# A change to a kernel

A Trainium2 kernel in Tile for eight cores. Each change is traced through the code before it is run; then its result is given, and at the end why.

## The inputs

From the reference program:

~~~python
kernel_name = 'mk_decoder_postln_d1_seqx_r4_e13aba'
~~~

The reference program's inputs, by name, type and shape, before any split over the cores:

~~~text
x: bfloat16 [32, 112, 256]
ctx_1024: bfloat16 [32, 375, 256]
L0_attn_Wq: bfloat16 [256, 256]
L0_attn_bq: bfloat16 [256]
L0_attn_Wk: bfloat16 [256, 256]
L0_attn_bk: bfloat16 [256]
L0_attn_Wv: bfloat16 [256, 256]
L0_attn_bv: bfloat16 [256]
L0_attn_Wo: bfloat16 [256, 256]
L0_attn_bo: bfloat16 [256]
L0_xattn_Wq: bfloat16 [256, 256]
L0_xattn_bq: bfloat16 [256]
L0_xattn_Wk: bfloat16 [256, 256]
L0_xattn_bk: bfloat16 [256]
L0_xattn_Wv: bfloat16 [256, 256]
L0_xattn_bv: bfloat16 [256]
L0_xattn_Wo: bfloat16 [256, 256]
L0_xattn_bo: bfloat16 [256]
L0_ffn_w_gate: bfloat16 [768, 256]
L0_ffn_w_up: bfloat16 [768, 256]
L0_ffn_w_down: bfloat16 [256, 768]
~~~

## The kernel

This version passes the check below. Parts that the changes do not touch are left out, as marked.

~~~python
import numpy as np
import ml_dtypes
from concourse import mybir
import concourse.bass as bass
F32 = mybir.dt.float32
BF = mybir.dt.bfloat16
I16 = mybir.dt.int16
AF = mybir.ActivationFunctionType
OP = mybir.AluOpType
AX = mybir.AxisListType
GROUPS = [list(range(8))]
ALL8 = ("core_a", "core_b", "hbm")
NB, L, S, D, H, DI = 4, 112, 375, 256, 16, 768
ST = 3
SP = S // ST
QMAX = 32767.0
def input_shard_spec():
    return {
        "x": (ALL8, None, None),
        "ctx_1024": (ALL8, None, None),
        "L0_ffn_w_gate": (ALL8, None),
        "L0_ffn_w_up": (ALL8, None),
        "L0_ffn_w_down": (None, ALL8),
    }
# ... lines 25 to 44 left out
ZFOLD = ["PDP", "DPD", "PDP", "PDX"]
ORDER = """
# ... lines 47 to 64 left out
class Plan:
    def __init__(self):
        self.tasks = {}
    def add(self, name, eng, dur, fn, **_):
        assert name not in self.tasks
        self.tasks[name] = (eng if isinstance(eng, str) else next(iter(eng)), fn)
    def emit(self):
        done = set()
        for word in ORDER.split():
            name, _, e = word.partition(":")
            eng, fn = self.tasks[name]
            fn({"A": "ACT", "D": "DVE", "P": "POOL", "": eng}[e])
            done.add(name)
        assert done == set(self.tasks)
def kernel(tc, ins, outs):
# ... lines 80 to 85 left out
    w_loc = nc.dram_tensor("ffn_gu_loc", [128, 384], BF)
    w_all = nc.dram_tensor("ffn_gu_all", [8, 128, 384], BF)
    d_loc = nc.dram_tensor("ffn_d_loc", [96, 256], BF)
    d_all = nc.dram_tensor("ffn_d_all", [8, 96, 256], BF)
    from contextlib import ExitStack
    with ExitStack() as es:
        cp = es.enter_context(tc.tile_pool(name="cp", bufs=1))
        wk = es.enter_context(tc.tile_pool(name="wk", bufs=2))
        sm = es.enter_context(tc.tile_pool(name="sm", bufs=8))
        as_ = ExitStack()
        ap = as_.enter_context(tc.tile_pool(name="ap", bufs=1))
        aw = as_.enter_context(tc.tile_pool(name="aw", bufs=2))
        U32 = mybir.dt.uint32
        junk = ap.tile([128, 512], BF, name="junk")
        nc.vector.memset(junk[:].bitcast(U32), 0)
        wpad = ap.tile([128, 2, 2, H, 32], BF, name="wpad")
        nc.gpsimd.memset(wpad[:].rearrange("p a k h e -> p (a k h) e")[:, :, 16:32].bitcast(U32), 0)
        bqrow = ap.tile([1, H, 32], BF, name="bqrow")
        nc.vector.memset(bqrow[:], 1.0)
        vs = ap.tile([L, NB, H, 17], BF, name="vs")
        nc.gpsimd.memset(vs[:].rearrange("p b h d -> p (b h) d")[:, :, 16:17], 1.0)
        vcd = ap.tile([SP, NB, ST, 8, 3, 16], BF, name="vcd")
        nc.gpsimd.memset(vcd[:].rearrange("p b t a c d -> p (b t a) c d")[:, :, 1].bitcast(U32), 0)
        neghalf = cp.tile([128, 1], F32, name="neghalf")
        nc.gpsimd.memset(neghalf[:], -0.5)
        fw = ap.tile([128, 704], BF, name="fw")
        nc.gpsimd.memset(fw[:].bitcast(U32), 0)
        xs = cp.tile([L + 1, NB, D], BF, name="xs")
        nc.sync.dma_start(out=xs[:L], in_=g("x").rearrange("b p c -> p b c"))
        identb_t = cp.tile([128, 128], BF, name="identb")
        nc.scalar.dma_start(out=identb_t[:], in_=c1_d[:])
        identb = identb_t[:]
        def wload(eng, name):
            t = cp.tile([128, 2, D], BF, name="w_" + name)
            eng.dma_start(out=t[:], in_=g(name).rearrange("(k p) n -> p k n", p=128))
            return t
# ... lines 122 to 124 left out
        c2 = cp.tile([128, 4 * L + L + 2], BF, name="c2")
# ... lines 126 to 130 left out
        ctxs = ap.tile([SP, NB, ST, D], BF, name="ctxs")
        def ctx_load(b):
            nc.sync.dma_start(out=ctxs[:, b], in_=g("ctx_1024")[b].rearrange("(p t) c -> p t c", t=ST))
        ctx_load(0)
        wk_c = wload(nc.sync, "L0_xattn_Wk")
        brow = cp.tile([128, 2, D], BF, name="brow")
# ... lines 137 to 139 left out
        bcol16 = cp.tile([128, 2], BF, name="bcol16")
# ... lines 141 to 148 left out
        x1 = cp.tile([L + 1, NB, D], BF, name="x1")
# ... lines 150 to 153 left out
        identf_t = cp.tile([128, 128], F32, name="identf")
        nc.gpsimd.tensor_copy(identf_t[:], identb)
        identf = identf_t[:]
        bqp = cp.tile([128, 4], F32, name="bqp")
        bcol = cp.tile([128, 2], F32, name="bcol")
        xT = ap.tile([128, 2, NB * L], BF, name="xT")
        ctxT = ap.tile([128, 2, NB, ST, SP], BF, name="ctxT")
        qT = ap.tile([128, 4, NB * L], BF, name="qT")
        kT = ap.tile([128, 4, NB * L], BF, name="kT")
        kcT = ap.tile([128, 2, NB, ST, SP], BF, name="kcT")
        vc = ap.tile([SP, NB, ST, D], BF, name="vc")
        rzs = ap.tile([L, NB, H], F32, name="rzs")
        zc = ap.tile([SP, NB, ST, 2, 4, 2], F32, name="zc")
        x2 = cp.tile([L, NB, D], F32, name="x2")
        x2m = cp.tile([L, NB], F32, name="x2m")
        x2T = cp.tile([128, 2, NB * L], F32, name="x2T")
        wg = cp.tile([128, 4, 8, 96], BF, name="wg")
        wd = cp.tile([128, 6, D], BF, name="wd")
        ps1 = ExitStack()
        pmm = ps1.enter_context(tc.tile_pool(name="pmm", bufs=4, space=bass.MemoryType.PSUM))
        psc = ps1.enter_context(tc.tile_pool(name="psc", bufs=2, space=bass.MemoryType.PSUM))
        def mm_tile(shape, dt=F32):
            return pmm.tile(shape, dt, name="mm", tag="mm")
        def warm(n, src, pool_tile):
            for _ in range(n):
                nc.tensor.matmul(pool_tile[:, :512], src[:, 0:128], src[:, 0:512], start=True, stop=True)
        ones_c = cp.tile([1, 1], BF, name="ones_c")
        nc.vector.memset(ones_c[:], 1.0)
        dummy = cp.tile([1, 1], F32, name="dummy")
        nc.scalar.activation(dummy[:], ones_c[:], AF.Exp)
        PLAN = Plan()
        add = PLAN.add
        P_ = {}
        W_ = {}
        def mm(tok, shape, dt=F32):
            P_[tok] = mm_tile(shape, dt)
            return P_[tok]
        def copy(e, dst, src_):
            if e == "ACT":
                nc.scalar.copy(dst, src_)
            else:
                nc.vector.tensor_copy(dst, src_)
        mmul = nc.tensor.matmul
        def t_warm(e):
            warm(5, junk, mm("warm", [128, 512]))
# ... lines 199 to 201 left out
        def f(e):
            p = mm("bqc", [128, 4])
            for m in range(4):
                mmul(p[:, m:m + 1], bqrow[:, m * 4:(m + 1) * 4].rearrange("p h e -> p (h e)"), ones_c[:], start=True, stop=True)
# ... lines 206 to 208 left out
            def f(e, k=k):
                tp = mm(f"xt{k}", [128, NB * L], BF)
                for b in range(NB):
                    nc.tensor.transpose(tp[:, b * L:(b + 1) * L], xs[:L, b, k * 128:(k + 1) * 128], identb[:L, :L])
# ... lines 213 to 215 left out
            add(f"wpad{i}", "DVE", 202, lambda e, i=i, w=w: nc.vector.tensor_copy(wpad[:, i, :, :, 0:16], w[:].rearrange("p k (h d) -> p k h d", h=H)), at=3700)
        add("bcol", "DVE", 70, lambda e: nc.vector.tensor_copy(bcol[:], bcol16[:]), at=6000)
        for m in range(4):
            for i, nm in enumerate("qk"):
                def f(e, m=m, i=i, nm=nm):
                    p = mm(f"p{nm}{m}", [128, NB, L])
                    for k in range(2):
                        mmul(p[:].rearrange("p b j -> p (b j)"), wpad[:, i, k].rearrange("p h e -> p (h e)")[:, m * 128:(m + 1) * 128], xT[:, k], start=k == 0, stop=k == 1)
                add(f"p{nm}{m}", "PE", 380, f, deps=["xT0", "xT1", f"wpad{i}"], alloc=("mm", f"p{nm}{m}"), at=5150)
            add(f"qT{m}", "ACT", 518, lambda e, m=m: nc.scalar.activation(qT[:, m], P_[f"pq{m}"][:].rearrange("p b j -> p (b j)"), AF.Identity, bias=bqp[:, m:m + 1], scale=1.0), deps=["bqp"], uses=[f"pq{m}"])
            add(f"kT{m}", "DVE", 535, lambda e, m=m: nc.vector.tensor_tensor(kT[:, m].rearrange("p (b j) -> p b j", b=NB), P_[f"pk{m}"][:], kb[:, m].unsqueeze(1).to_broadcast([128, NB, L]), OP.add), uses=[f"pk{m}"])
        def vsl(t, h):
            v = t.rearrange("p a c d -> p a (c d)")
            return v[:, h // 2, 16 * (h % 2):16 * (h % 2) + 32]
        sp16 = lambda a: a.rearrange("p (h d) -> p h d", h=H)
        sp4 = lambda a: a.rearrange("p (a c d) -> p a c d", a=8, c=2)
        def add_ln(pre, py_tok, b, dst, deps_dst):
            def f1(e):
                W_[pre + "st"] = sm.tile([L, 6], F32, name="st")
                nc.vector.bn_stats(W_[pre + "st"][:], P_[py_tok][:])
            def f2(e):
                W_[pre + "ag"] = sm.tile([L, 2], F32, name="ag")
                nc.vector.bn_aggr(W_[pre + "ag"][:], W_[pre + "st"][:])
            def f3(e):
                W_[pre + "ve"] = sm.tile([L, 1], F32, name="ve")
                nc.vector.tensor_scalar(W_[pre + "ve"][:], W_[pre + "ag"][:, 1:2], 1e-5, None, OP.add)
            def f4(e):
                W_[pre + "rs"] = sm.tile([L, 1], F32, name="rs")
                nc.gpsimd.tensor_tensor(W_[pre + "rs"][:], W_[pre + "ve"][:], neghalf[:L], OP.pow)
            def f5(e):
                nc.vector.tensor_scalar(dst, P_[py_tok][:], W_[pre + "ag"][:, 0:1], W_[pre + "rs"][:], OP.subtract, OP.mult)
# ... lines 247 to 253 left out
        for b in range(NB):
            bs = slice(b * L, (b + 1) * L)
            def f(e, b=b, bs=bs):
                pv = mm(f"pv{b}", [L, D])
                for k in range(2):
                    mmul(pv[:], xT[:, k, bs], wv_s[:, k], start=k == 0, stop=k == 1)
            add(f"pv{b}", "PE", 220, f, deps=["xT0", "xT1"], alloc=("mm", f"pv{b}"), at=6500)
            add(f"vs{b}", "DVE", 335, lambda e, b=b: nc.vector.tensor_tensor(vs[:, b, :, 0:16], sp16(P_[f"pv{b}"][:]), sp16(brow[:L, 0]), OP.add), uses=[f"pv{b}"], at=6500)
            for gp in range(2):
                def f(e, b=b, gp=gp, bs=bs):
                    sp = psc.tile([128, 2, 512], F32, name="sc", tag="sc")
                    P_[f"ss{b}{gp}"] = sp
                    for m in range(4):
                        for gg in range(2):
                            r = 32 * (gp * 2 + gg)
                            mmul(sp[:L, gg, m * L:(m + 1) * L], kT[r:r + 32, m, bs], qT[r:r + 32, m, bs], start=True, stop=True)
                def fe(e, b=b, gp=gp):
                    if b not in e_s:
                        e_s[b] = ap.tile([L, 4, 4, L], BF, name=f"e_s{b}")
                    nc.scalar.activation(e_s[b][:, gp * 2:gp * 2 + 2].rearrange("p g m q -> p g (m q)"), P_[f"ss{b}{gp}"][:L, :, :4 * L], AF.Exp, scale=0.25)
                add(f"ss{b}{gp}", "PE", 240, f, mode="r32", deps=[f"qT{m}" for m in range(4)] + [f"kT{m}" for m in range(4)], alloc=("sc", f"ss{b}{gp}"))
                add(f"se{b}{gp}", "ACT", 798, fe, uses=[f"ss{b}{gp}"])
            def f(e, b=b):
                uz = mm(f"uz{b}", [L, H, 17])
                for h in range(H):
                    mmul(uz[:, h], e_s[b][:, h % 4, h // 4], vs[:, b, h], start=True, stop=True)
            add(f"uz{b}", "PE", 1000, f, deps=[f"se{b}0", f"se{b}1", f"vs{b}"], alloc=("mm", f"uz{b}"))
            add(f"rs{b}", "DVE", 169, lambda e, b=b: nc.vector.reciprocal(rzs[:, b], P_[f"uz{b}"][:, :, 16]), uses=[f"uz{b}"])
            def f(e, b=b):
                W_[f"an{b}"] = aw.tile([L, H, 16], BF, name="an", bufs=4)
                nc.vector.tensor_tensor(W_[f"an{b}"][:], P_[f"uz{b}"][:, :, 0:16], rzs[:, b].unsqueeze(2).to_broadcast([L, H, 16]), OP.mult)
            add(f"an{b}", "DVE", 330, f, deps=[f"rs{b}"], uses=[f"uz{b}"])
            def f(e, b=b):
                tp = mm(f"at_{b}", [128, 2, L], BF)
                an = W_[f"an{b}"][:].rearrange("p h d -> p (h d)")
                for k in range(2):
                    nc.tensor.transpose(tp[:, k], an[:, k * 128:(k + 1) * 128], identb[:L, :L])
            add(f"at_{b}", "PE", 110, f, deps=[f"an{b}"], alloc=("mm", f"at_{b}"))
            def f(e, b=b):
                W_[f"at{b}"] = aw.tile([128, 2, L], BF, name="at", bufs=4)
                copy(e, W_[f"at{b}"][:], P_[f"at_{b}"][:])
            add(f"at{b}", {"DVE": 181, "ACT": 260}, 0, f, uses=[f"at_{b}"])
            def f(e, b=b):
                py = mm(f"py{b}", [L, D])
                for k in range(2):
                    mmul(py[:], W_[f"at{b}"][:, k], wo_s[:, k], start=k == 0, stop=False)
                mmul(py[:], ia[:L + 1], xs[:, b], start=False, stop=True)
            add(f"py{b}", "PE", 330, f, deps=[f"at{b}"], alloc=("mm", f"py{b}"))
            add_ln(f"s{b}", f"py{b}", b, x1[:L, b], [])
            def f(e, b=b):
                tp = mm(f"x1t{b}", [128, 2, L], BF)
                for k in range(2):
                    nc.tensor.transpose(tp[:, k], x1[:L, b, k * 128:(k + 1) * 128], identb[:L, :L])
            add(f"x1t{b}", "PE", 110, f, deps=[f"s{b}ln"], alloc=("mm", f"x1t{b}"))
            def f(e, b=b):
                W_[f"x1T{b}"] = aw.tile([128, 2, L], BF, name="x1T", bufs=4)
                copy(e, W_[f"x1T{b}"][:], P_[f"x1t{b}"][:])
            add(f"x1T{b}", {"DVE": 181, "ACT": 260}, 0, f, uses=[f"x1t{b}"])
            def f(e, b=b):
                pq = mm(f"pc{b}", [128, 2, L])
                for m in range(2):
                    for k in range(2):
                        mmul(pq[:, m], wq_c[:, k, m * 128:(m + 1) * 128], W_[f"x1T{b}"][:, k], start=k == 0, stop=k == 1)
            add(f"pc{b}", "PE", 200, f, deps=[f"x1T{b}"], alloc=("mm", f"pc{b}"))
            def f(e, b=b):
                q = ap.tile([128, 2, 2, L], BF, name=f"qc{b}")
                nc.vector.tensor_tensor(q[:], P_[f"pc{b}"][:].unsqueeze(2).to_broadcast([128, 2, 2, L]), mask.unsqueeze(1).unsqueeze(3).to_broadcast([128, 2, 2, L]), OP.mult)
                qc[b] = q
# ... lines 322 to 324 left out
                def f(e, b=b, k=k):
                    tp = mm(f"ct{b}{k}", [128, ST, 128], BF)
                    for t in range(ST):
                        nc.tensor.transpose(tp[:, t, :SP], ctxs[:, b, t, k * 128:(k + 1) * 128], identb[:SP, :SP])
# ... lines 329 to 331 left out
                def f(e, b=b, m=m):
                    pk = mm(f"ck{b}{m}", [128, ST * SP])
                    for k in range(2):
                        mmul(pk[:], wk_c[:, k, m * 128:(m + 1) * 128], ctxT[:, k, b].rearrange("p t s -> p (t s)"), start=k == 0, stop=k == 1)
                def fk(e, b=b, m=m):
                    dst, src_ = kcT[:, m, b].rearrange("p t s -> p (t s)"), P_[f"ck{b}{m}"][:]
                    if e == "ACT":
                        nc.scalar.activation(dst, src_, AF.Identity, bias=bcol[:, m:m + 1], scale=1.0)
                    else:
                        nc.vector.tensor_scalar(dst, src_, bcol[:, m:m + 1], None, OP.add)
# ... lines 342 to 344 left out
                def f(e, b=b, t=t):
                    pv = mm(f"cv{b}{t}", [SP, D])
                    for k in range(2):
                        mmul(pv[:], ctxT[:, k, b, t], wv_c[:, k], start=k == 0, stop=k == 1)
                add(f"cv{b}{t}", "PE", 220, f, deps=[f"cT{b}0", f"cT{b}1"], alloc=("mm", f"cv{b}{t}"))
                add(f"vc{b}{t}", "DVE", 335, lambda e, b=b, t=t: nc.vector.tensor_tensor(vc[:, b, t], P_[f"cv{b}{t}"][:], brow[:SP, 1], OP.add), uses=[f"cv{b}{t}"])
            for t in range(ST):
                for gp in range(2):
                    def f(e, b=b, t=t, gp=gp):
                        sp = psc.tile([128, 2, 512], F32, name="sc", tag="sc")
                        P_[f"cs{b}{t}{gp}"] = sp
                        for m in range(2):
                            for gg in range(2):
                                r = 32 * (gp * 2 + gg)
                                mmul(sp[:SP, gg, m * 2 * L:(m + 1) * 2 * L], kcT[r:r + 32, m, b, t], qc[b][r:r + 32, m].rearrange("p a l -> p (a l)"), start=True, stop=True)
                    def fe(e, b=b, t=t, gp=gp):
                        if b not in e_c:
                            e_c[b] = ap.tile([SP, ST, 4, 2, 2, L], BF, name=f"e_c{b}")
                        nc.scalar.activation(e_c[b][:, t, gp * 2:gp * 2 + 2].rearrange("p g m a l -> p g (m a l)"), P_[f"cs{b}{t}{gp}"][:SP, :, :4 * L], AF.Exp, scale=0.25)
# ... lines 364 to 368 left out
                def f(e, b=b, t=t):
                    W_[f"zf{b}{t}"] = aw.tile([SP, H, 56], BF, name="zf", bufs=4)
                    ev = e_c[b][:, t].rearrange("p g m a l -> p (g m a) l")
                    (nc.gpsimd if e == "POOL" else nc.vector).tensor_tensor(W_[f"zf{b}{t}"][:], ev[:, :, 0:56], ev[:, :, 56:112], OP.add)
                if hv:
                    add(f"zf{b}{t}", {"POOL": 1829} if zm == "P" else {"DVE": 535}, 0, f, deps=[f"ce{b}{t}0", f"ce{b}{t}1"])
                def f(e, b=b, t=t, nj=nj):
                    pz = mm(f"cz{b}{t}", [128, H, 14])
                    ev = W_[f"zf{b}{t}"][:] if nj == 4 else e_c[b][:, t].rearrange("p g m a l -> p (g m a) l")
                    for c in range(nj):
                        mmul(pz[:], identb[:SP, :], ev[:, :, c * 14:(c + 1) * 14], start=c == 0, stop=c == nj - 1)
                add(f"cz{b}{t}", "PE", 120 * nj, f, deps=[f"zf{b}{t}"] if hv else [f"ce{b}{t}0", f"ce{b}{t}1"], alloc=("mm", f"cz{b}{t}"))
                def f(e, b=b, t=t):
                    nc.vector.tensor_reduce(zc[:, b, t].rearrange("p m g a -> p g m a"), P_[f"cz{b}{t}"][:SP].rearrange("p (g m a) j -> p g m a j", g=4, m=2), AX.X, OP.add)
                add(f"zr{b}{t}", "DVE", 298, f, uses=[f"cz{b}{t}"])
                def f(e, b=b, t=t):
                    W_[f"rz{b}{t}"] = aw.tile([SP, H], F32, name="rzc", bufs=12)
                    nc.vector.reciprocal(W_[f"rz{b}{t}"][:], zc[:, b, t].rearrange("p m g a -> p (m g a)"))
                add(f"rz{b}{t}", "DVE", 169, f, deps=[f"zr{b}{t}"])
                def f(e, b=b, t=t):
                    r4 = W_[f"rz{b}{t}"][:].rearrange("p (a c) -> p a c", c=2).unsqueeze(3).to_broadcast([SP, 8, 2, 16])
                    ins = (nc.gpsimd if e == "POOL" else nc.vector).tensor_tensor(vcd[:, b, t, :, 0:3:2, :], vc[:, b, t].rearrange("p (a c d) -> p a c d", a=8, c=2), r4, OP.mult)
                    if e == "POOL":
                        last_pool[0] = ins.ins
                add(f"vd{b}{t}", {"POOL": 569, "DVE": 330}, 0, f, deps=[f"rz{b}{t}", f"vc{b}{t}"])
            def av(u, m, t, b=b):
                for gg in range(4):
                    for p2 in range(2):
                        mmul(u[32 * gg:32 * gg + 32], vsl(vcd[:, b, t], m * 8 + gg * 2 + p2), e_c[b][:, t, gg, m, p2], start=t == 0 and p2 == 0, stop=t == 2 and p2 == 1, tile_position=(0, 32 * gg))
            if b < NB - 1:
                def f(e, b=b, av=av):
                    u = mm(f"cu{b}", [128, 2, L])
                    for m in range(2):
                        for gg in range(4):
                            for i, (t, p2) in enumerate((t, p2) for t in range(ST) for p2 in range(2)):
                                mmul(u[32 * gg:32 * gg + 32, m], vsl(vcd[:, b, t], m * 8 + gg * 2 + p2), e_c[b][:, t, gg, m, p2], start=i == 0, stop=i == 5, tile_position=(0, 32 * gg))
# ... lines 405 to 410 left out
                        def f(e, b=b, t=t, m=m, av=av):
                            if t == 0:
                                mm(f"cu{b}{m}", [128, L])
                            av(P_[f"cu{b}{m}"], m, t)
# ... lines 415 to 417 left out
            def f(e, b=b):
                W_[f"ca{b}"] = aw.tile([128, 2, L], BF, name="atc", bufs=4)
                if b < NB - 1:
                    copy(e, W_[f"ca{b}"][:], P_[f"cu{b}"][:])
                else:
                    nc.vector.tensor_copy(W_[f"ca{b}"][:, 0], P_[f"cu{b}0"][:])
                    nc.vector.tensor_copy(W_[f"ca{b}"][:, 1], P_[f"cu{b}1"][:])
            add(f"ca{b}", {"DVE": 181, "ACT": 260} if b < NB - 1 else {"DVE": 250}, 0, f, uses=toks, deps=last)
            def f(e, b=b):
                py = mm(f"cy{b}", [L, D])
                for k in range(2):
                    mmul(py[:], W_[f"ca{b}"][:, k], wo_c[:, k], start=k == 0, stop=False)
                mmul(py[:], ia[:L + 1], x1[:, b], start=False, stop=True)
            add(f"cy{b}", "PE", 330, f, deps=[f"ca{b}"], alloc=("mm", f"cy{b}"))
            add_ln(f"c{b}", f"cy{b}", b, x2[:, b], [])
            add(f"xm{b}", "DVE", 331, lambda e, b=b: nc.vector.tensor_reduce(x2m[:, b:b + 1], x2[:, b], AX.X, OP.max, apply_absolute_value=True), deps=[f"c{b}ln"])
            def f(e, b=b):
                tp = mm(f"x2t{b}", [128, 2, L])
                for k in range(2):
                    nc.tensor.transpose(tp[:, k], x2[:, b, k * 128:(k + 1) * 128], identf[:L, :L])
# ... lines 438 to 440 left out
        am = ap.tile([128, 22], F32, name="am")
        ws = ap.tile([128, 22], F32, name="ws")
        wi = ap.tile([128, 22], F32, name="wi")
        wqi = ap.tile([128, 22, 32], I16, name="wqi")
        wdq = ap.tile([128, 22, 32], BF, name="wdq")
        gup = ap.tile([128, 2, 2, 96], BF, name="gup")
        dnp = ap.tile([96, 2, 128], BF, name="dnp")
# ... lines 448 to 452 left out
        add("wqi", "POOL", 1315, lambda e: nc.gpsimd.tensor_tensor(wqi[:], fwv, bc3(wi[:]), OP.mult), deps=["wi"])
        add("wdq", "POOL", 1315, lambda e: nc.gpsimd.tensor_tensor(wdq[:], wqi[:], bc3(ws[:]), OP.mult), deps=["wqi"])
        def f(e):
            tpw = mm("tpw", [128, 2, 2, 96], BF)
            for k in range(2):
                for u in range(2):
                    nc.tensor.transpose(tpw[:, k, u], wdf[0:96, u * 256 + k * 128:u * 256 + (k + 1) * 128], identb[:96, :96])
        add("tpw", "PE", 200, f, deps=["wdq"], alloc=("mm", "tpw"))
        add("gup", {"DVE": 270, "ACT": 380}, 0, lambda e: copy(e, gup[:], P_["tpw"][:]), uses=["tpw"])
        def f(e):
            tpd = mm("tpd", [96, 2, 128], BF)
            for k in range(2):
                nc.tensor.transpose(tpd[:, k], wdf[:, 512 + k * 96:512 + (k + 1) * 96], identb)
        add("tpd", "PE", 120, f, deps=["wdq"], alloc=("mm", "tpd"))
        add("dnp", {"DVE": 200, "ACT": 280}, 0, lambda e: copy(e, dnp[:], P_["tpd"][:]), uses=["tpd"])
        def f(e):
            nc.sync.dma_start(out=w_loc[:], in_=gup[:].rearrange("p k u c -> p (k u c)"))
            nc.sync.dma_start(out=d_loc[:], in_=dnp[:].rearrange("p k c -> p (k c)"))
        add("wst", "SP", 1200, f, deps=["gup", "dnp"])
        def f(e):
            with tc.collective(replica_groups=GROUPS, shared_outs=[w_all[:], d_all[:]], sems=1) as cc:
                (recv,) = cc.sems
                i1 = cc.remote_dma_broadcast_einops(w_all[:].flatten(), w_loc[:].flatten(), remote_sem=recv, repeat="R c -> S (R c)")
                i2 = cc.remote_dma_broadcast_einops(d_all[:].flatten(), d_loc[:].flatten(), remote_sem=recv, repeat="R c -> S (R c)")
                cc.wait_inc(recv, i1 + i2, acquire=[w_all[:], d_all[:]])
        add("wbc", "POOL", 600, f, deps=["wst", "wst_"])
        add("wst_", "DMA", 2500, lambda e: None, deps=["wst"])
        add("wuse", "DMA", 18000, lambda e: None, deps=["wbc"])
        def f(e):
            for k4 in range(4):
                nc.sync.dma_start(out=wg[:, k4], in_=w_all[:, :, k4 * 96:(k4 + 1) * 96].rearrange("r p c -> p r c"))
            nc.sync.dma_start(out=wd[:], in_=d_all[:].rearrange("r i n -> (r i) n").rearrange("(j p) n -> p j n", p=128))
        add("wld", "SP", 3000, f, deps=["wbc"])
        ET = mybir.EngineType
        with tc.manual_schedule(engines={ET.PE, ET.Activation, ET.DVE, ET.Pool}):
            PLAN.emit()
        tc.hold_ready_signals(GROUPS, last_pool[0])
        ps1.close()
        as_.close()
        fp = es.enter_context(tc.tile_pool(name="fp", bufs=1, reuse_waits="tile"))
        pf = es.enter_context(tc.tile_pool(name="pf", bufs=6, space=bass.MemoryType.PSUM, reuse_waits="tile"))
        pe = es.enter_context(tc.tile_pool(name="pe", bufs=2, space=bass.MemoryType.PSUM, reuse_waits="tile"))
        ones_q = cp.tile([4, 128], F32, name="ones_q")
        nc.gpsimd.memset(ones_q[:], 1.0 / QMAX)
        def gmax(mx, n, name):
            P = mx.shape[0]
            tp = pe.tile([n, 128], F32, name="ex", tag="ex")
            nc.tensor.transpose(tp[:, :P], mx, identf[:P, :P])
            snd = cp.tile([n, 1], F32, name="snd_" + name)
            nc.vector.tensor_reduce(snd[:], tp[:, :P], AX.X, OP.max)
            rcv = cp.tile([n, 8], F32, name="rcv_" + name)
            with tc.collective(replica_groups=GROUPS, shared_outs=[rcv[:]], sems=1) as cc:
                (rs_,) = cc.sems
                inc = cc.remote_dma_broadcast_einops(rcv[:], snd[:], remote_sem=rs_, repeat="R p f -> S p (R f)")
                cc.wait_inc(rs_, inc, acquire=[rcv[:]])
            m = cp.tile([128, n], F32, name="m_" + name)
            bc = pe.tile([128, n, 8], F32, name="ex3", tag="ex")
            if n == 1:
                rhs = rcv[:]
            else:
                dg = cp.tile([n, n, 8], F32, name="dg_" + name)
                nc.vector.tensor_tensor(dg[:], rcv[:].unsqueeze(1).to_broadcast([n, n, 8]), identf[:n, :n].unsqueeze(2).to_broadcast([n, n, 8]), OP.mult)
                rhs = dg[:].rearrange("p a r -> p (a r)")
            nc.tensor.matmul(bc[:].rearrange("p a r -> p (a r)"), ones_q[:n], rhs, start=True, stop=True)
            nc.vector.tensor_reduce(m[:], bc[:], AX.X, OP.max)
            return m
        N = NB * L
        V = nc.vector
        small = lambda name: fp.tile([128, 1], F32, name=name)
        mx1 = sm.tile([L, 1], F32, name="mx1")
        V.tensor_reduce(mx1[:], x2m[:], AX.X, OP.max)
        sgd = fp.tile([1, 1], F32, name="sgd")
        nc.scalar.activation(sgd[:], mx1[0:1], AF.Sigmoid)
        mq1 = gmax(mx1[:], 1, "x")
        x2h = fp.tile([L, NB, D], BF, name="x2h")
        nc.scalar.copy(x2h[:], x2[:])
        x2l = fp.tile([L, NB, D], BF, name="x2l")
        nc.gpsimd.tensor_tensor(x2l[:], x2[:], x2h[:], OP.subtract)
        fj = fp.tile([128, 512], BF, name="fjunk")
        nc.gpsimd.memset(fj[:].bitcast(U32), 0)
        warm(9, fj, pf.tile([128, 512], F32, name="pt", tag="pt"))
        s1 = small("s1")
        V.tensor_scalar(s1[:], mq1[:], 1e-12, None, OP.max)
        i1_ = small("i1")
        V.reciprocal(i1_[:], s1[:])
        xqi = fp.tile([128, 2, N], I16, name="xqi")
        xqb = fp.tile([128, 2, N], BF, name="xqb")
        for k in range(2):
            if k == 0:
                V.tensor_scalar(xqi[:, k], x2T[:, k], i1_[:], None, OP.mult)
            else:
                nc.scalar.activation(xqi[:, k], x2T[:, k], AF.Copy, scale=i1_[:])
            V.tensor_scalar(xqb[:, k], xqi[:, k], s1[:], None, OP.mult)
        gu = [fp.tile([128, 6, N], BF, name="gate_b"), fp.tile([128, 6, N], BF, name="up_b")]
        sg0 = fp.tile([128, 6, N], BF, name="sg0")
        aa = [fp.tile([128, 2, 2, N], BF, name=f"aa{c}") for c in range(3)]
        ab = [fp.tile([128, 2, 2, N], BF, name=f"ab{c}") for c in range(3)]
        ta = [fp.tile([128, 2, N], BF, name=f"ta{c}") for c in range(3)]
        tb = [fp.tile([128, 2, N], BF, name=f"tb{c}") for c in range(3)]
        m4 = fp.tile([128, 4], F32, name="m4")
        flat = lambda t: t.rearrange("p a b -> p (a b)")
        def fold(t3, name, dst):
            a = fp.tile([128, 2, N], BF, name="f0" + name)
            V.tensor_tensor(flat(a[:]), flat(t3[0][:]), flat(t3[1][:]), OP.max)
            b = fp.tile([128, 2, N], BF, name="f1" + name)
            V.tensor_tensor(flat(b[:]), flat(a[:]), flat(t3[2][:]), OP.max)
            n = N
            v = b
            for lvl in range(2):
                n //= 2
                w = fp.tile([128, 2, n], BF, name=f"f{lvl + 2}" + name)
                V.tensor_tensor(w[:], v[:, :, 0:n], v[:, :, n:2 * n], OP.max)
                v = w
            V.tensor_reduce(dst, v[:], AX.X, OP.max)
        for c in range(3):
            for u in range(2):
                for j in (2 * c, 2 * c + 1):
                    pt = pf.tile([128, N], F32, name="pt", tag="pt")
                    for k in range(2):
                        nc.tensor.matmul(pt[:], wg[:, 2 * k + u].rearrange("p r c -> p (r c)")[:, j * 128:(j + 1) * 128], xqb[:, k], start=k == 0, stop=k == 1)
                    nc.scalar.copy(gu[u][:, j], pt[:])
                    if u == 0:
                        nc.scalar.activation(sg0[:, j], pt[:], AF.Sigmoid)
            pr = slice(2 * c, 2 * c + 2)
            for u in range(2):
                V.tensor_scalar(flat(aa[c][:, u]).bitcast(I16), flat(gu[u][:, pr]).bitcast(I16), 0x7FFF, None, OP.bitwise_and)
                if u == 0:
                    V.tensor_tensor(flat(ab[c][:, 0]), flat(aa[c][:, 0]), flat(sg0[:, pr]), OP.mult)
            (nc.gpsimd if c < 2 else V).tensor_tensor(flat(ab[c][:, 1]), flat(ab[c][:, 0]), flat(aa[c][:, 1]), OP.mult)
            V.tensor_tensor(ta[c][:], aa[c][:, :, 0], aa[c][:, :, 1], OP.max)
            V.tensor_tensor(tb[c][:], ab[c][:, :, 0], ab[c][:, :, 1], OP.max)
        fold(ta, "a", m4[:, 0:2])
        fold(tb, "b", m4[:, 2:4])
        mq = gmax(m4[:], 4, "f")
        warm(7, fj, pf.tile([128, 512], F32, name="pt", tag="pt"))
        s2 = fp.tile([128, 2], F32, name="s2")
        V.tensor_scalar(s2[:], mq[:, 0:2], 1e-12, None, OP.max)
        i2_ = fp.tile([128, 2], F32, name="i2")
        V.reciprocal(i2_[:], s2[:])
        s3, s4, f3, f4, t3, t4 = (small(n) for n in ("s3", "s4", "f3", "f4", "t3", "t4"))
        def scales():
            V.scalar_tensor_tensor(s3[:], mq[:, 0:1], 2.5e-5, mq[:, 2:3], OP.mult, OP.add)
            V.scalar_tensor_tensor(t4[:], mq[:, 0:1], 0.8, s3[:], OP.mult, OP.add)
            V.tensor_scalar(s3[:], s3[:], 1e-12, None, OP.max)
            V.scalar_tensor_tensor(t4[:], t4[:], mq[:, 1:2], mq[:, 3:4], OP.mult, OP.add)
            V.reciprocal(f3[:], s3[:])
            V.tensor_scalar(s4[:], t4[:], 1e-12, None, OP.max)
            V.scalar_tensor_tensor(f3[:], s2[:, 0:1], 1.0 / 65536.0, f3[:], OP.mult, OP.mult)
            V.reciprocal(f4[:], s4[:])
            V.scalar_tensor_tensor(f4[:], s3[:], s2[:, 1:2], f4[:], OP.mult, OP.mult)
        gi = fp.tile([128, 6, N], I16, name="gi")
        ui = fp.tile([128, 6, N], I16, name="ui")
        sg = fp.tile([128, 6, N], BF, name="sg")
        si = fp.tile([128, 6, N], mybir.dt.uint16, name="si")
        g2 = fp.tile([128, 6, N], BF, name="g2")
        g3 = fp.tile([128, 6, N], I16, name="g3")
        o = fp.tile([128, 6, N], BF, name="o")
        oi = fp.tile([128, 6, N], I16, name="oi")
        ob = fp.tile([128, 6, N], BF, name="ob")
        wds = fp.tile([128, 6, D], BF, name="wds")
        py = [pf.tile([L, D], F32, name="py", tag="pt") for b in range(NB)]
        for b in range(NB):
            nc.tensor.matmul(py[b][:], identb[:L, :L], x2h[:, b], start=True, stop=False)
            nc.tensor.matmul(py[b][:], identb[:L, :L], x2l[:, b], start=False, stop=False)
        for c in range(3):
            fl = lambda t: flat(t[:, 2 * c:2 * c + 2])
            V.tensor_scalar(fl(gi), fl(gu[0]), i2_[:, 0:1], None, OP.mult)
            nc.scalar.activation(fl(sg), fl(gi), AF.Sigmoid, scale=s2[:, 0:1])
            nc.scalar.activation(fl(ui), fl(gu[1]), AF.Copy, scale=i2_[:, 1:2])
            if c == 0:
                scales()
        nc.scalar.activation(flat(wds[:]), flat(wd[:]), AF.Copy, scale=s4[:])
        for c in range(3):
            fl = lambda t: flat(t[:, 2 * c:2 * c + 2])
            V.tensor_scalar(fl(si), fl(sg), 65536.0, 65535.0, OP.mult, OP.min)
            V.tensor_tensor(fl(g2), fl(si), fl(gi), OP.mult)
            V.tensor_scalar(fl(g3), fl(g2), f3[:], None, OP.mult)
            V.tensor_tensor(fl(o), fl(g3), fl(ui), OP.mult)
            V.tensor_scalar(fl(oi), fl(o), f4[:], None, OP.mult)
            (nc.gpsimd if c < 1 else V).tensor_copy(fl(ob), fl(oi))
            for b in range(NB):
                for j in (2 * c, 2 * c + 1):
                    nc.tensor.matmul(py[b][:], ob[:, j, b * L:(b + 1) * L], wds[:, j], start=False, stop=j == 5)
        yb = fp.tile([L, NB, D], BF, name="yb")
        for b in range(NB):
            st = sm.tile([L, 6], F32, name="st")
            V.bn_stats(st[:], py[b][:])
            ag = sm.tile([L, 2], F32, name="ag")
            V.bn_aggr(ag[:], st[:])
            rs = sm.tile([L, 1], F32, name="rs")
            ve = sm.tile([L, 1], F32, name="ve")
            V.tensor_scalar(ve[:], ag[:, 1:2], 1e-5, None, OP.add)
            nc.gpsimd.tensor_tensor(rs[:], ve[:], neghalf[:L], OP.pow)
            if b % 2:
                nm = sm.tile([L, 1], F32, name="nm")
                V.scalar_tensor_tensor(nm[:], ag[:, 0:1], -1.0, rs[:], OP.mult, OP.mult)
                nc.scalar.activation(yb[:, b], py[b][:], AF.Identity, bias=nm[:], scale=rs[:])
            else:
                V.tensor_scalar(yb[:, b], py[b][:], ag[:, 0:1], rs[:], OP.subtract, OP.mult)
        ya = fp.tile([L, 8, NB * D], BF, name="ya")
        with tc.collective(replica_groups=GROUPS, shared_outs=[ya[:]], sems=1) as cc:
            (rs_,) = cc.sems
            inc = cc.remote_dma_broadcast_einops(ya[:], yb[:].rearrange("p b c -> p (b c)"), remote_sem=rs_, repeat="R p f -> S p R f")
            cc.wait_inc(rs_, inc, acquire=[ya[:]])
        ov = out.rearrange("(r b) p c -> p r b c", r=8)
        for r in range(8):
            eng = nc.sync if r % 2 == 0 else nc.scalar
            eng.dma_start(out=ov[:, r], in_=ya[:, r].rearrange("p (b c) -> p b c", b=NB))
~~~

## The check

Each version is built for the chip and then run in the instruction-level simulator with its race detector on. The run must end, and the outputs must be finite and agree with the reference within bounds. A version can fail by a data race, a semaphore race, a deadlock, NaN or inf, wrong values, a read of memory that it has not written, or a refusal by the build. The simulator fills memory that was never written with NaN and refuses most reads of bytes that still belong to an earlier tile. Tile gives a tile its slot at its first write; tiles of one tag take their slots in the order in which the code first writes them, while other ready work may be reordered; a deadlock over slots is found when the kernel is built. The race detector takes semaphore waits and drains, with what follows from them, as order. Queue order serves between TensorE's matmuls and transposes, except in the row-tile case below; on another engine it does not order a compute instruction's write after an earlier compute instruction's read, whatever the distance. It also counts as data races, when nothing orders them, two engines on one PSUM bank and 32-partition quadrant, reads included; two matmuls from different row tiles of one tiling mode into one bank and quadrant; and two Pool instructions in which different Q7 cores both read or both write the same 16 partitions, the cores being counted from each operand's start partition. A wait on an engine's compute instruction covers its earlier compute instructions. Most reads of SBUF or PSUM bytes last written under another tensor's name are refused, padding included.

## Change 1, to the kernel above

~~~diff
--- before.py
+++ after.py
@@ -516,139 +516,178 @@
             nc.tensor.matmul(bc[:].rearrange("p a r -> p (a r)"), ones_q[:n], rhs, start=True, stop=True)
             nc.vector.tensor_reduce(m[:], bc[:], AX.X, OP.max)
             return m
-        N = NB * L
-        V = nc.vector
-        small = lambda name: fp.tile([128, 1], F32, name=name)
-        mx1 = sm.tile([L, 1], F32, name="mx1")
-        V.tensor_reduce(mx1[:], x2m[:], AX.X, OP.max)
-        sgd = fp.tile([1, 1], F32, name="sgd")
-        nc.scalar.activation(sgd[:], mx1[0:1], AF.Sigmoid)
-        mq1 = gmax(mx1[:], 1, "x")
-        x2h = fp.tile([L, NB, D], BF, name="x2h")
-        nc.scalar.copy(x2h[:], x2[:])
-        x2l = fp.tile([L, NB, D], BF, name="x2l")
-        nc.gpsimd.tensor_tensor(x2l[:], x2[:], x2h[:], OP.subtract)
-        fj = fp.tile([128, 512], BF, name="fjunk")
-        nc.gpsimd.memset(fj[:].bitcast(U32), 0)
-        warm(9, fj, pf.tile([128, 512], F32, name="pt", tag="pt"))
-        s1 = small("s1")
-        V.tensor_scalar(s1[:], mq1[:], 1e-12, None, OP.max)
-        i1_ = small("i1")
-        V.reciprocal(i1_[:], s1[:])
-        xqi = fp.tile([128, 2, N], I16, name="xqi")
-        xqb = fp.tile([128, 2, N], BF, name="xqb")
-        for k in range(2):
-            if k == 0:
-                V.tensor_scalar(xqi[:, k], x2T[:, k], i1_[:], None, OP.mult)
-            else:
-                nc.scalar.activation(xqi[:, k], x2T[:, k], AF.Copy, scale=i1_[:])
-            V.tensor_scalar(xqb[:, k], xqi[:, k], s1[:], None, OP.mult)
-        gu = [fp.tile([128, 6, N], BF, name="gate_b"), fp.tile([128, 6, N], BF, name="up_b")]
-        sg0 = fp.tile([128, 6, N], BF, name="sg0")
-        aa = [fp.tile([128, 2, 2, N], BF, name=f"aa{c}") for c in range(3)]
-        ab = [fp.tile([128, 2, 2, N], BF, name=f"ab{c}") for c in range(3)]
-        ta = [fp.tile([128, 2, N], BF, name=f"ta{c}") for c in range(3)]
-        tb = [fp.tile([128, 2, N], BF, name=f"tb{c}") for c in range(3)]
-        m4 = fp.tile([128, 4], F32, name="m4")
-        flat = lambda t: t.rearrange("p a b -> p (a b)")
-        def fold(t3, name, dst):
-            a = fp.tile([128, 2, N], BF, name="f0" + name)
-            V.tensor_tensor(flat(a[:]), flat(t3[0][:]), flat(t3[1][:]), OP.max)
-            b = fp.tile([128, 2, N], BF, name="f1" + name)
-            V.tensor_tensor(flat(b[:]), flat(a[:]), flat(t3[2][:]), OP.max)
-            n = N
-            v = b
-            for lvl in range(2):
-                n //= 2
-                w = fp.tile([128, 2, n], BF, name=f"f{lvl + 2}" + name)
-                V.tensor_tensor(w[:], v[:, :, 0:n], v[:, :, n:2 * n], OP.max)
-                v = w
-            V.tensor_reduce(dst, v[:], AX.X, OP.max)
-        for c in range(3):
-            for u in range(2):
+        with tc.manual_schedule(engines={ET.PE, ET.Activation, ET.DVE, ET.Pool}):
+            N = NB * L
+            V = nc.vector
+            small = lambda name: fp.tile([128, 1], F32, name=name)
+            mx1 = sm.tile([L, 1], F32, name="mx1")
+            V.tensor_reduce(mx1[:], x2m[:], AX.X, OP.max)
+            sgd = fp.tile([1, 1], F32, name="sgd")
+            nc.scalar.activation(sgd[:], mx1[0:1], AF.Sigmoid)
+            mq1 = gmax(mx1[:], 1, "x")
+            fj = fp.tile([128, 512], BF, name="fjunk")
+            nc.gpsimd.memset(fj[:].bitcast(U32), 0)
+            warm(5, fj, pf.tile([128, 512], F32, name="pt", tag="pt"))
+            s1 = small("s1")
+            V.tensor_scalar(s1[:], mq1[:], 1e-12, None, OP.max)
+            i1_ = small("i1")
+            V.reciprocal(i1_[:], s1[:])
+            warm(4, fj, pf.tile([128, 512], F32, name="pt", tag="pt"))
+            xqi = fp.tile([128, 2, N], I16, name="xqi")
+            xqb = fp.tile([128, 2, N], BF, name="xqb")
+            for k in range(2):
+                if k == 0:
+                    V.tensor_scalar(xqi[:, k], x2T[:, k], i1_[:], None, OP.mult)
+                else:
+                    nc.scalar.activation(xqi[:, k], x2T[:, k], AF.Copy, scale=i1_[:])
+                V.tensor_scalar(xqb[:, k], xqi[:, k], s1[:], None, OP.mult)
+            x2h = fp.tile([L, NB, D], BF, name="x2h")
+            nc.gpsimd.tensor_copy(x2h[:], x2[:])
+            x2l = fp.tile([L, NB, D], BF, name="x2l")
+            nc.gpsimd.tensor_tensor(x2l[:], x2[:], x2h[:], OP.subtract)
+            gu = [fp.tile([128, 6, N], BF, name="gate_b"), fp.tile([128, 6, N], BF, name="up_b")]
+            sg0 = fp.tile([128, 6, N], BF, name="sg0")
+            aa = [fp.tile([128, 2, 2, N], BF, name=f"aa{c}") for c in range(3)]
+            ab = [fp.tile([128, 2, 2, N], BF, name=f"ab{c}") for c in range(3)]
+            ta = [fp.tile([128, 2, N], BF, name=f"ta{c}") for c in range(3)]
+            tb = [fp.tile([128, 2, N], BF, name=f"tb{c}") for c in range(3)]
+            m4 = fp.tile([128, 4], F32, name="m4")
+            flat = lambda t: t.rearrange("p a b -> p (a b)")
+            fa = [fp.tile([128, 2, N >> max(0, i - 1)], BF, name=f"fa{i}") for i in range(4)]
+            fb = [fp.tile([128, 2, N >> max(0, i - 1)], BF, name=f"fb{i}") for i in range(4)]
+            mul = lambda eng, o_, x_, y_: eng.tensor_tensor(flat(o_), flat(x_), flat(y_), OP.mult)
+            def tmax(o_, x_, y_):
+                V.tensor_tensor(o_, x_, y_, OP.max)
+            def absv(c, u):
+                V.tensor_scalar(flat(aa[c][:, u]).bitcast(I16), flat(gu[u][:, 2 * c:2 * c + 2]).bitcast(I16), 0x7FFF, None, OP.bitwise_and)
+            for c in range(3):
+                pts = {}
+                for u in (1, 0):
+                    for j in (2 * c, 2 * c + 1):
+                        pts[u, j] = pf.tile([128, N], F32, name="pt", tag="pt")
+                        for k in range(2):
+                            nc.tensor.matmul(pts[u, j][:], wg[:, 2 * k + u].rearrange("p r c -> p (r c)")[:, j * 128:(j + 1) * 128], xqb[:, k], start=k == 0, stop=k == 1)
+                        nc.scalar.copy(gu[u][:, j], pts[u, j][:])
                 for j in (2 * c, 2 * c + 1):
-                    pt = pf.tile([128, N], F32, name="pt", tag="pt")
-                    for k in range(2):
-                        nc.tensor.matmul(pt[:], wg[:, 2 * k + u].rearrange("p r c -> p (r c)")[:, j * 128:(j + 1) * 128], xqb[:, k], start=k == 0, stop=k == 1)
-                    nc.scalar.copy(gu[u][:, j], pt[:])
-                    if u == 0:
-                        nc.scalar.activation(sg0[:, j], pt[:], AF.Sigmoid)
-            pr = slice(2 * c, 2 * c + 2)
-            for u in range(2):
-                V.tensor_scalar(flat(aa[c][:, u]).bitcast(I16), flat(gu[u][:, pr]).bitcast(I16), 0x7FFF, None, OP.bitwise_and)
-                if u == 0:
-                    V.tensor_tensor(flat(ab[c][:, 0]), flat(aa[c][:, 0]), flat(sg0[:, pr]), OP.mult)
-            (nc.gpsimd if c < 2 else V).tensor_tensor(flat(ab[c][:, 1]), flat(ab[c][:, 0]), flat(aa[c][:, 1]), OP.mult)
-            V.tensor_tensor(ta[c][:], aa[c][:, :, 0], aa[c][:, :, 1], OP.max)
-            V.tensor_tensor(tb[c][:], ab[c][:, :, 0], ab[c][:, :, 1], OP.max)
-        fold(ta, "a", m4[:, 0:2])
-        fold(tb, "b", m4[:, 2:4])
-        mq = gmax(m4[:], 4, "f")
-        warm(7, fj, pf.tile([128, 512], F32, name="pt", tag="pt"))
-        s2 = fp.tile([128, 2], F32, name="s2")
-        V.tensor_scalar(s2[:], mq[:, 0:2], 1e-12, None, OP.max)
-        i2_ = fp.tile([128, 2], F32, name="i2")
-        V.reciprocal(i2_[:], s2[:])
-        s3, s4, f3, f4, t3, t4 = (small(n) for n in ("s3", "s4", "f3", "f4", "t3", "t4"))
-        def scales():
-            V.scalar_tensor_tensor(s3[:], mq[:, 0:1], 2.5e-5, mq[:, 2:3], OP.mult, OP.add)
-            V.scalar_tensor_tensor(t4[:], mq[:, 0:1], 0.8, s3[:], OP.mult, OP.add)
-            V.tensor_scalar(s3[:], s3[:], 1e-12, None, OP.max)
-            V.scalar_tensor_tensor(t4[:], t4[:], mq[:, 1:2], mq[:, 3:4], OP.mult, OP.add)
-            V.reciprocal(f3[:], s3[:])
-            V.tensor_scalar(s4[:], t4[:], 1e-12, None, OP.max)
-            V.scalar_tensor_tensor(f3[:], s2[:, 0:1], 1.0 / 65536.0, f3[:], OP.mult, OP.mult)
-            V.reciprocal(f4[:], s4[:])
-            V.scalar_tensor_tensor(f4[:], s3[:], s2[:, 1:2], f4[:], OP.mult, OP.mult)
-        gi = fp.tile([128, 6, N], I16, name="gi")
-        ui = fp.tile([128, 6, N], I16, name="ui")
-        sg = fp.tile([128, 6, N], BF, name="sg")
-        si = fp.tile([128, 6, N], mybir.dt.uint16, name="si")
-        g2 = fp.tile([128, 6, N], BF, name="g2")
-        g3 = fp.tile([128, 6, N], I16, name="g3")
-        o = fp.tile([128, 6, N], BF, name="o")
-        oi = fp.tile([128, 6, N], I16, name="oi")
-        ob = fp.tile([128, 6, N], BF, name="ob")
-        wds = fp.tile([128, 6, D], BF, name="wds")
-        py = [pf.tile([L, D], F32, name="py", tag="pt") for b in range(NB)]
-        for b in range(NB):
-            nc.tensor.matmul(py[b][:], identb[:L, :L], x2h[:, b], start=True, stop=False)
-            nc.tensor.matmul(py[b][:], identb[:L, :L], x2l[:, b], start=False, stop=False)
-        for c in range(3):
-            fl = lambda t: flat(t[:, 2 * c:2 * c + 2])
-            V.tensor_scalar(fl(gi), fl(gu[0]), i2_[:, 0:1], None, OP.mult)
-            nc.scalar.activation(fl(sg), fl(gi), AF.Sigmoid, scale=s2[:, 0:1])
-            nc.scalar.activation(fl(ui), fl(gu[1]), AF.Copy, scale=i2_[:, 1:2])
-            if c == 0:
-                scales()
-        nc.scalar.activation(flat(wds[:]), flat(wd[:]), AF.Copy, scale=s4[:])
-        for c in range(3):
-            fl = lambda t: flat(t[:, 2 * c:2 * c + 2])
-            V.tensor_scalar(fl(si), fl(sg), 65536.0, 65535.0, OP.mult, OP.min)
-            V.tensor_tensor(fl(g2), fl(si), fl(gi), OP.mult)
-            V.tensor_scalar(fl(g3), fl(g2), f3[:], None, OP.mult)
-            V.tensor_tensor(fl(o), fl(g3), fl(ui), OP.mult)
-            V.tensor_scalar(fl(oi), fl(o), f4[:], None, OP.mult)
-            (nc.gpsimd if c < 1 else V).tensor_copy(fl(ob), fl(oi))
+                    nc.scalar.activation(sg0[:, j], pts[0, j][:], AF.Sigmoid)
+                sgc = sg0[:, 2 * c:2 * c + 2]
+                absv(c, 1)
+                absv(c, 0)
+                mul(V, ab[c][:, 0], aa[c][:, 0], sgc)
+                if c < 2:
+                    mul(nc.gpsimd, ab[c][:, 1], ab[c][:, 0], aa[c][:, 1])
+                else:
+                    mul(V, ab[c][:, 1], ab[c][:, 0], aa[c][:, 1])
+                tmax(ta[c][:], aa[c][:, :, 0], aa[c][:, :, 1])
+                if c == 1:
+                    tmax(tb[0][:], ab[0][:, :, 0], ab[0][:, :, 1])
+                    tmax(flat(fa[0][:]), flat(ta[0][:]), flat(ta[1][:]))
+                if c == 2:
+                    tmax(tb[2][:], ab[2][:, :, 0], ab[2][:, :, 1])
+                    tmax(flat(fa[1][:]), flat(fa[0][:]), flat(ta[2][:]))
+                    tmax(flat(fb[0][:]), flat(tb[0][:]), flat(tb[2][:]))
+                    tmax(tb[1][:], ab[1][:, :, 0], ab[1][:, :, 1])
+                    h = N // 2
+                    tmax(fa[2][:], fa[1][:, :, 0:h], fa[1][:, :, h:N])
+                    tmax(flat(fb[1][:]), flat(fb[0][:]), flat(tb[1][:]))
+                    tmax(fa[3][:], fa[2][:, :, 0:h // 2], fa[2][:, :, h // 2:h])
+                    tmax(fb[2][:], fb[1][:, :, 0:h], fb[1][:, :, h:N])
+                    V.tensor_reduce(m4[:, 0:2], fa[3][:], AX.X, OP.max)
+                    tmax(fb[3][:], fb[2][:, :, 0:h // 2], fb[2][:, :, h // 2:h])
+                    V.tensor_reduce(m4[:, 2:4], fb[3][:], AX.X, OP.max)
+            mq = gmax(m4[:], 4, "f")
+            s2 = fp.tile([128, 2], F32, name="s2")
+            V.tensor_scalar(s2[:], mq[:, 0:2], 1e-12, None, OP.max)
+            i2_ = fp.tile([128, 2], F32, name="i2")
+            V.reciprocal(i2_[:], s2[:])
+            s3, s4, f3, f4, t3, t4 = (small(n) for n in ("s3", "s4", "f3", "f4", "t3", "t4"))
+            def scales():
+                V.scalar_tensor_tensor(s3[:], mq[:, 0:1], 2.5e-5, mq[:, 2:3], OP.mult, OP.add)
+                V.scalar_tensor_tensor(t4[:], mq[:, 0:1], 0.8, s3[:], OP.mult, OP.add)
+                V.tensor_scalar(s3[:], s3[:], 1e-12, None, OP.max)
+                V.scalar_tensor_tensor(t4[:], t4[:], mq[:, 1:2], mq[:, 3:4], OP.mult, OP.add)
+                V.reciprocal(f3[:], s3[:])
+                V.tensor_scalar(s4[:], t4[:], 1e-12, None, OP.max)
+                V.scalar_tensor_tensor(f3[:], s2[:, 0:1], 1.0 / 65536.0, f3[:], OP.mult, OP.mult)
+                V.reciprocal(f4[:], s4[:])
+                V.scalar_tensor_tensor(f4[:], s3[:], s2[:, 1:2], f4[:], OP.mult, OP.mult)
+            gi = fp.tile([128, 6, N], I16, name="gi")
+            ui = fp.tile([128, 6, N], I16, name="ui")
+            sg = fp.tile([128, 6, N], BF, name="sg")
+            si = fp.tile([128, 6, N], mybir.dt.uint16, name="si")
+            g2 = fp.tile([128, 6, N], BF, name="g2")
+            g3 = fp.tile([128, 6, N], I16, name="g3")
+            o = fp.tile([128, 6, N], BF, name="o")
+            oi = fp.tile([128, 6, N], I16, name="oi")
+            ob = fp.tile([128, 6, N], BF, name="ob")
+            wds = fp.tile([128, 6, D], BF, name="wds")
+            py = [pf.tile([L, D], F32, name="py", tag="pt") for b in range(NB)]
             for b in range(NB):
-                for j in (2 * c, 2 * c + 1):
-                    nc.tensor.matmul(py[b][:], ob[:, j, b * L:(b + 1) * L], wds[:, j], start=False, stop=j == 5)
-        yb = fp.tile([L, NB, D], BF, name="yb")
-        for b in range(NB):
-            st = sm.tile([L, 6], F32, name="st")
-            V.bn_stats(st[:], py[b][:])
-            ag = sm.tile([L, 2], F32, name="ag")
-            V.bn_aggr(ag[:], st[:])
-            rs = sm.tile([L, 1], F32, name="rs")
-            ve = sm.tile([L, 1], F32, name="ve")
-            V.tensor_scalar(ve[:], ag[:, 1:2], 1e-5, None, OP.add)
-            nc.gpsimd.tensor_tensor(rs[:], ve[:], neghalf[:L], OP.pow)
-            if b % 2:
-                nm = sm.tile([L, 1], F32, name="nm")
-                V.scalar_tensor_tensor(nm[:], ag[:, 0:1], -1.0, rs[:], OP.mult, OP.mult)
-                nc.scalar.activation(yb[:, b], py[b][:], AF.Identity, bias=nm[:], scale=rs[:])
-            else:
-                V.tensor_scalar(yb[:, b], py[b][:], ag[:, 0:1], rs[:], OP.subtract, OP.mult)
+                nc.tensor.matmul(py[b][:], identb[:L, :L], x2h[:, b], start=True, stop=False)
+                nc.tensor.matmul(py[b][:], identb[:L, :L], x2l[:, b], start=False, stop=False)
+            fl = lambda t, c: flat(t[:, 2 * c:2 * c + 2])
+            quant = lambda o_, x_, f: V.tensor_scalar(o_, x_, f, None, OP.mult)
+            quant(fl(gi, 0), fl(gu[0], 0), i2_[:, 0:1])
+            quant(fl(gi, 1), fl(gu[0], 1), i2_[:, 0:1])
+            scales()
+            quant(fl(ui, 0), fl(gu[1], 0), i2_[:, 1:2])
+            for c in range(2):
+                nc.scalar.activation(fl(sg, c), fl(gi, c), AF.Sigmoid, scale=s2[:, 0:1])
+            nc.scalar.activation(fl(gi, 2), fl(gu[0], 2), AF.Copy, scale=i2_[:, 0:1])
+            nc.scalar.activation(fl(sg, 2), fl(gi, 2), AF.Sigmoid, scale=s2[:, 0:1])
+            nc.scalar.activation(fl(ui, 1), fl(gu[1], 1), AF.Copy, scale=i2_[:, 1:2])
+            nc.scalar.activation(fl(ui, 2), fl(gu[1], 2), AF.Copy, scale=i2_[:, 1:2])
+            nc.scalar.activation(flat(wds[:]), flat(wd[:]), AF.Copy, scale=s4[:])
+            def sig_int(c):
+                V.tensor_scalar(fl(si, c), fl(sg, c), 65536.0, 65535.0, OP.mult, OP.min)
+            def silu(eng, c):
+                eng.tensor_tensor(fl(g2, c), fl(si, c), fl(gi, c), OP.mult)
+            def times_up(c):
+                V.tensor_tensor(fl(o, c), fl(g3, c), fl(ui, c), OP.mult)
+            sig_int(0)
+            silu(V, 0)
+            sig_int(1)
+            silu(V, 1)
+            quant(fl(g3, 0), fl(g2, 0), f3[:])
+            quant(fl(g3, 1), fl(g2, 1), f3[:])
+            times_up(0)
+            sig_int(2)
+            quant(fl(oi, 0), fl(o, 0), f4[:])
+            nc.gpsimd.tensor_copy(fl(ob, 0), fl(oi, 0))
+            silu(V, 2)
+            times_up(1)
+            quant(fl(g3, 2), fl(g2, 2), f3[:])
+            quant(fl(oi, 1), fl(o, 1), f4[:])
+            nc.gpsimd.tensor_copy(fl(ob, 1), fl(oi, 1))
+            times_up(2)
+            quant(fl(oi, 2), fl(o, 2), f4[:])
+            V.tensor_copy(fl(ob, 2), fl(oi, 2))
+            warm(8, g2[:, 0:2].rearrange("p a b -> p (a b)"), pf.tile([128, 512], F32, name="pt", tag="pt"))
+            for c in range(3):
+                for b in range(NB):
+                    for j in (2 * c, 2 * c + 1):
+                        nc.tensor.matmul(py[b][:], ob[:, j, b * L:(b + 1) * L], wds[:, j], start=False, stop=j == 5)
+            yb = fp.tile([L, NB, D], BF, name="yb")
+            st = fp.tile([L, NB, 6], F32, name="st3")
+            ag = fp.tile([L, NB, 2], F32, name="ag3")
+            ve = fp.tile([L, NB], F32, name="ve3")
+            rs = fp.tile([L, NB], F32, name="rs3")
+            nm = fp.tile([L, NB], F32, name="nm3")
+            for h in range(2):
+                for b in (2 * h, 2 * h + 1):
+                    V.bn_stats(st[:, b], py[b][:])
+                for b in (2 * h, 2 * h + 1):
+                    V.bn_aggr(ag[:, b], st[:, b])
+                hs = slice(2 * h, 2 * h + 2)
+                V.tensor_scalar(ve[:, hs], ag[:, hs, 1], 1e-5, None, OP.add)
+                nc.gpsimd.tensor_tensor(rs[:, hs], ve[:, hs], neghalf[:L].to_broadcast([L, 2]), OP.pow)
+            for b in range(NB):
+                if b % 2:
+                    V.scalar_tensor_tensor(nm[:, b:b + 1], ag[:, b, 0:1], -1.0, rs[:, b:b + 1], OP.mult, OP.mult)
+                    nc.scalar.activation(yb[:, b], py[b][:], AF.Identity, bias=nm[:, b:b + 1], scale=rs[:, b:b + 1])
+            for b in range(NB):
+                if b % 2 == 0:
+                    V.tensor_scalar(yb[:, b], py[b][:], ag[:, b, 0:1], rs[:, b:b + 1], OP.subtract, OP.mult)
         ya = fp.tile([L, 8, NB * D], BF, name="ya")
         with tc.collective(replica_groups=GROUPS, shared_outs=[ya[:]], sems=1) as cc:
             (rs_,) = cc.sems
~~~

### Trace

1. Hunks in order.
 - The whole feed-forward tail, from `N = NB * L` through `yb`, goes under a second `tc.manual_schedule` on PE, ACT, DVE and Pool. It includes both `gmax` collectives. The `ya` collective stays outside.
 - `warm(9)` becomes `warm(5)` plus `warm(4)`, two tiles of tag "pt". `x2h` moves from ACT to Pool and later.
 - `fold` is replaced by `fa`, `fb` and interleaved maxima. Each chunk holds four "pt" tiles in `pts`, with the up half first.
 - `warm(7, fj, ...)` goes. `warm(8, g2...)` comes in after the `py` tiles are first written.
 - Quantisation moves between engines: `gi` chunk 2 on ACT, `ui` chunk 0 on DVE, `ob` chunk 1 on Pool.
 - The final statistics use `st3`, `ag3`, `ve3`, `rs3`, `nm3` in `fp`, with the power taken two columns at a time.

2. Does fixed order create a cycle? Within the four engines the order is the code order. A data dependency points to an earlier line, so only a slot wait could point forward. Tag "pt" has 6 slots. The tiles in first-write order are: 1 and 2 for warms, 3 to 6 for c=0, 7 to 10 for c=1, 11 to 14 for c=2, 15 to 18 for `py`, 19 for the last warm.

3. First trip, c=0: tiles 3 and 4 are up and 5 and 6 are gate. Together with warm tiles 1 and 2 they fill 6 slots. The gate tiles stay until `nc.scalar.activation(sg0[:, j], pts[0, j][:], AF.Sigmoid)`. Middle trip: tiles 7 and 8 can take the slots of 1 and 2, whose only accesses are PE writes. Tiles 9 and 10 need two of 3 to 6, last read in c=0. Last trip: 11 to 14 need tiles read in c=0 or c=1. In each case the releasing read stands earlier on ACT and waits only for earlier matmuls. At most four tiles of a trip are live, so no forward slot wait appears.

4. `py` tiles 15 to 18 are first written by `start=True` identity matmuls, after every c=2 read in the code. Four stay live until normalisation. Does `warm(8)` then lack a slot? Four of six are held, and tile 19 takes one of the two others, whose readers precede it. It can finish without touching a `py` bank. Tag "ex" holds two tiles per `gmax`: `tp` is read by the `snd` reduction and `bc` by the `m` reduction, both before the next `gmax` writes.

5. Collectives under fixed order: does any core wait before it sends? `gmax` emits the broadcast before `cc.wait_inc(...)`, and `snd` is reduced ahead of it from a transpose. Nothing before the send needs a later line. All eight cores run the same order. The first manual block already carries one such collective in "wbc", followed by `tc.hold_ready_signals(GROUPS, last_pool[0])`. How the builder places the ready signals of `rcv_x` and `rcv_f` within the new block is not printed. No printed line shows a cycle, but this is a residual uncertainty.

6. `x2h`: is it written before use? `nc.gpsimd.tensor_copy(x2h[:], x2[:])` is SBUF to SBUF, so Pool may do it. `x2l` then subtracts it, and both cover 112 partitions from partition 0. Each Q7 core thus reads partitions it wrote itself. The py identity matmuls that read both come afterwards. A different rounding of the high half would be largely compensated by `x2l`.

7. The maxima. `ab[c]` is [128, u, j, N]. `ab[c][:, 0]` has shape [128, 2, 448] and flattens to 896, as do `sgc` and `aa[c][:, 1]`. At c=1: `tb[0]` needs `ab[0][:, 1]`, which Pool wrote at c=0, and `fa[0]` takes `ta[0]` and `ta[1]`. At c=2: `fa[1]` adds `ta[2]`, `fb[0]` takes `tb[0]` and `tb[2]`, `tb[1]` is then written, and `fb[1]` reads it afterwards. All three chunks enter both chains.

8. Fold shapes: `N >> max(0, i - 1)` gives 448, 448, 224, 112. With h=224, `fa[2]` receives 224 columns from two halves, and `fa[3]` receives 112 from two halves of `fa[2]`. The reductions write `m4[:, 0:2]` and `m4[:, 2:4]`, so all four columns exist before `gmax(m4[:], 4, "f")`. These tiles equal the removed `f0` to `f3` in size, so space hardly changes.

9. Quantisation order. `scales()` follows `s2`, `i2_` and `mq`. `sg` chunks 0 and 1 follow `gi` 0 and 1. `gi` chunk 2 is written on ACT just before its sigmoid, with the same form as `xqi[:, 1]`: AF.Copy, pointer scale, I16 output. All `ui` chunks are written once: 0 on DVE, 1 and 2 on ACT. Then per chunk `si`, `g2`, `g3`, `o`, `oi`, `ob` appear in dependency order. For chunk 1: `silu(V, 1)`, `quant(fl(g3, 1)...)`, `times_up(1)`, `oi` and Pool `ob`. For chunk 2 the DVE copy ends the chain. No chunk is skipped.

10. Does `warm(8, g2[:, 0:2]...)` read unwritten bytes? The view is [128, 896]; columns 0:512 lie in chunk 0, which `silu(V, 0)` wrote in full. Its magnitude is at most about 65535 × 32767, near 2.1e9; a product summed over 128 terms is below 6e20, finite in fp32. No line reads the result.

11. Accumulation in `py`: per the Trainium skill's PSUM page, a starting matmul clears the written bits of its whole bank on the quadrants written, so two groups open at once in one bank and quadrant must not both start. Each `py` is its own tile, padded to a bank, and the warm has another bank. For each b the products run j=0 to 5 over the three trips, with `stop=j == 5` last. The group is intact.

12. Statistics. `st[:, b]` is [112, 6] and `ag[:, b]` is [112, 2]. For h=0, `ag[:, 0:2, 1]` is a [112, 2] stepped view, matching `ve[:, 0:2]`; for h=1 the slices are 2:4. `neghalf[:L].to_broadcast([L, 2])` is a [112, 1] value repeated, written by the initial memset. Pool reads SBUF only and starts at partition 0 in every operand. The two halves write disjoint columns of `rs`.

13. Can ACT and DVE meet on one `py` bank? DVE touches `py[1]` and `py[3]` only in `bn_stats`. ACT's read needs `rs`, which waits on Pool, then `ve`, then `bn_aggr`, then that `bn_stats`. Even banks are read by DVE alone. PE's last write precedes `bn_stats` through Tile's dependency. That chain closes the collision the PSUM page warns of.

14. Names: the new `h`, `st`, `ag`, `mul` and `fl` come after `PLAN.emit()`, so the earlier closures have already run. `_consts` and part of `add_ln` are left out and unaffected by any printed change. `ya` waits on `yb`, all four columns of which are written.

15. Forecast: no fault is found. The riskiest new access is the late warm beside four live `py` tiles; its own pt slot, out of six, closes it. The main remaining doubt is how collectives behave in the longer manual block, which points to a deadlock if anything fails. A pass is expected.

Verdict before the run: it passes the check (chance of passing: 82 in 100).

### Result

The version passed the check.

## Why change 1 passed

A near version read memory that it had not written, or went out of bounds:

~~~text
concourse.bass_interp.WorkerFailure: Worker process crashed during simulation: 1 (exit code 1), 2 (exit code 1), 3 (exit code 1), 4 (exit code 1), 5 (exit code 1), 6 (exit code 1), 7 (exit code 1), 8 (exit code 1)
Worker 1 raised RuntimeError: Attempt to read data for sbuf tensor s4_1452 (id: 180) accessed memory that's potentially conflicting with
- e_s2_378 (line 272, id: 55)
(The other workers' errors are in this exception's `raised`, and on stderr.)
~~~

From that version to this one (the hunks that bear on the fault; 5 others are left out):

~~~diff
--- before.py
+++ after.py
@@ -627,4 +630,6 @@
             quant(fl(gi, 0), fl(gu[0], 0), i2_[:, 0:1])
             quant(fl(gi, 1), fl(gu[0], 1), i2_[:, 0:1])
+            scales()
+            quant(fl(ui, 0), fl(gu[1], 0), i2_[:, 1:2])
             for c in range(2):
                 nc.scalar.activation(fl(sg, c), fl(gi, c), AF.Sigmoid, scale=s2[:, 0:1])
@@ -634,6 +639,4 @@
             nc.scalar.activation(fl(ui, 2), fl(gu[1], 2), AF.Copy, scale=i2_[:, 1:2])
             nc.scalar.activation(flat(wds[:]), flat(wd[:]), AF.Copy, scale=s4[:])
-            scales()
-            quant(fl(ui, 0), fl(gu[1], 0), i2_[:, 1:2])
             def sig_int(c):
                 V.tensor_scalar(fl(si, c), fl(sg, c), 65536.0, 65535.0, OP.mult, OP.min)
~~~

The place most easily broken is the position of `scales()`. It writes `s4`, and the ACT instruction `nc.scalar.activation(flat(wds[:]), flat(wd[:]), AF.Copy, scale=s4[:])` reads it. Under `tc.manual_schedule` the code order stands on each listed engine, across engines Tile makes a read wait for a write that stands before it in the code, and a tile gets its slot at its first write. In this version `scales()` comes right after the two `gi` quantisations, ahead of that activation, so `V.tensor_scalar(s4[:], t4[:], 1e-12, None, OP.max)` has written `s4` first.

The near version called `scales()` after the activation. The read then met bytes that still belonged to an earlier tile. The message names that pair: a read of `s4_1452` against `e_s2_378`, the attention tile from the closed `ap` pool. The rule is the check's: most reads of bytes that still belong to an earlier tile are refused, this one among them.

The other readers also come later: outside `scales()`, `f3` and `f4` are first used in `quant(fl(g3, 0), fl(g2, 0), f3[:])` and `quant(fl(oi, 0), fl(o, 0), f4[:])`, after `scales()` in both versions.

Inside the manual block `cc.wait_inc` itself adds no Pool wait by default, because it only declares a count; later accesses to `rcv` wait for it. In tag "pt", `py` holds four of six slots, so the last warm tile has a slot free.

The trace in hindsight. The forecast was right. Step 9 came nearest to the deciding point, by placing `scales()` after `s2`, `i2_` and `mq`, but it did not state the deciding relation: `scales()` stands before the `wds` activation that reads `s4`. Step 15 named the late warm as the riskiest access; the near version's message concerns `s4` instead. The result settles the doubt of steps 5 and 15 about collectives in the manual block for this simulator; on the chip it is not run. Step 14 rested on left-out lines when it called `_consts` and `add_ln` unaffected.

To carry over. When instructions are reordered by hand inside a manual schedule, check for each scale or bias operand that the helper which writes it is called before the first instruction on any engine that reads it.
